# A change to a kernel

A Trainium2 kernel in raw Bass. Each change is traced through the code before it is run; then its result is given, and at the end why.

## The inputs

From the reference program:

~~~python
kernel_name = 'mk_cond_resid_d2_seqx_r8_1b612b'
_drawn_inputs = setup_inputs
def setup_inputs(seed: int=0):
    np.random.seed(seed)
    _w = jnp.asarray
    def _rec_inputs():
        import jax
        import jax.numpy as jnp
        _rk = jax.random.key(seed)
        x = -0.000125 + 0.9999 * jax.random.normal(jax.random.fold_in(_rk, 1), (64, 32, 512), jnp.float32)
        _lenS = 32 - jax.random.randint(jax.random.fold_in(_rk, 7), (64,), 0, max(1, 32 // 4) + 1, jnp.int32)
        _lenS2 = 32 - jax.random.randint(jax.random.fold_in(_rk, 8), (64,), 0, max(1, 32 // 4) + 1, jnp.int32)
        condB_codebook = -0.0625 + 0.715345 * jax.random.normal(jax.random.fold_in(_rk, 11), (64,), jnp.float32)
        itok_B_0_15 = jax.random.randint(jax.random.fold_in(_rk, 12), (64,), 0, 16, jnp.int32)
        return (x, condB_codebook, itok_B_0_15)
    x, condB_codebook, itok_B_0_15 = _rec_inputs()
    def _L0_cond_setup():
        import jax, jax.numpy as jnp
        import numpy as np
        GROUP = 128
        LORA_ALPHA = 32.0
        LORA_RANK = 64
        key = jax.random.key(seed)
        k1, k2, k3, k4 = jax.random.split(key, 4)
        O, I = (512, 512)
        x = jax.random.normal(k1, (4, 256, I), dtype=jnp.float32)
        weight = jax.random.normal(k2, (O, I), dtype=jnp.float32) * 0.02
        wg = weight.reshape(O, I // GROUP, GROUP)
        scale_log = jnp.log(jnp.clip(jnp.max(jnp.abs(wg), axis=2, keepdims=True), 1e-05))
        codebook = jnp.array([-1.0, -0.25, 0.0, 1.0], dtype=jnp.float32)
        lora_A = jax.random.normal(k3, (LORA_RANK, I), dtype=jnp.float32) * 0.02
        lora_B = jax.random.normal(k4, (O, LORA_RANK), dtype=jnp.float32) * 0.02
        return {'x': x, 'weight': weight, 'scale_log': scale_log, 'codebook': codebook, 'lora_A': lora_A, 'lora_B': lora_B}
    _L0_cond_all = _L0_cond_setup()
    _L0_cond_in = {k: v for k, v in _L0_cond_all.items() if k in ('weight', 'scale_log', 'lora_A', 'lora_B')}
    del _L0_cond_all
    def _L1_cond_setup():
        import jax, jax.numpy as jnp
        import numpy as np
        B, C, T = (64, 32, 512)
        S, D = (16, 32)
        key = jax.random.key(seed)
        k1, k2, k3 = jax.random.split(key, 3)
        x = jax.random.normal(k1, (B, C, T), dtype=jnp.float32)
        condition = jax.random.randint(k2, (B,), 0, S, dtype=jnp.int64)
        bound = float(np.sqrt(6.0 / C))
        weights = jax.random.uniform(k3, (S, C, D), dtype=jnp.float32, minval=-bound, maxval=bound)
        return {'x': x, 'condition': condition, 'weights': weights}
    _L1_cond_all = _L1_cond_setup()
    _L1_cond_in = {k: v for k, v in _L1_cond_all.items() if k in ('weights',)}
    del _L1_cond_all
    return {'x': x, 'condB_codebook': condB_codebook, 'itok_B_0_15': itok_B_0_15, 'L0_cond_weight': _L0_cond_in['weight'], 'L0_cond_scale_log': _L0_cond_in['scale_log'], 'L0_cond_lora_A': _L0_cond_in['lora_A'], 'L0_cond_lora_B': _L0_cond_in['lora_B'], 'L1_cond_weights': _L1_cond_in['weights']}
def setup_inputs(seed=0):
    import zlib
    import numpy as np
    out = dict(_drawn_inputs(seed))
    spreads = {}
    factors = {}
    for name, (base, spread) in spreads.items():
        noise = np.random.default_rng([zlib.crc32(name.encode()), seed]).standard_normal(out[name].shape)
        drawn = base * np.exp(spread * noise) if base else spread * noise
        out[name] = jnp.asarray(drawn.astype(out[name].dtype))
    for name, factor in factors.items():
        out[name] = (out[name] * factor).astype(out[name].dtype)
    return out
~~~

## The kernel

This version passes the check below.

~~~python
from contextlib import ExitStack
import concourse.bass as bass
from concourse import mybir
ALU = mybir.AluOpType
ACT = mybir.ActivationFunctionType
F32 = mybir.dt.float32
F32R = mybir.dt.float32r
I32 = mybir.dt.int32
AX_X = mybir.AxisListType.X
P = 128
BIG = 1.5e38
SLOTS = 8
LORA_SCALE = 32.0 / 64.0
LOG2E = 1.4426950408889634
LN2_HI = 0.693359375
LN2_LO = -2.12194440e-4
ROUND = 1.5 * 2.0 ** 23 + 127.0
EXP_COEFFS = [1 / 5040.0, 1 / 720.0, 1 / 120.0, 1 / 24.0, 1 / 6.0, 0.5, 1.0]
def build(nc, x, codebook, tokens, weight, scale_log, lora_a, lora_b, experts, out):
    B, C, T = x.shape
    O, I = weight.shape
    R = lora_a.shape[0]
    L = codebook.shape[0]
    G = scale_log.shape[1]
    NE = experts.shape[0]
    PB = P // C
    RT = B * C // P
    OC = O // P
    IC = I // P
    HALVES = 2
    HO = O // HALVES
    UH = OC // HALVES
    NB_OUT = 3
    STORES = ((4, 4, 4, 4), (4, 4, 4, 2, 1, 1))
    LT = 2
    SHARED_SLOT = SLOTS - 1
    POOL_ADD_AT = (9,11,13)
    POOL_SLOTS = (4, 3)
    PE_UNITS = 1
    KEEP_WARM = (8,0)
    WARM_UP = 10
    Z_FIRST = (15,0,1)
    EARLY = sum(Z_FIRST)
    LATE_HIGH = 11
    TURN_AT = (12,13)
    assert G == IC and T == I and L == 64
    x_rows = x.rearrange("b c t -> (b c) t").rearrange("(r p) t -> p r t", p=P)
    out_rows = out.rearrange("b c t -> (b c) t").rearrange("(r p) t -> p r t", p=P)
    picked_dram = nc.dram_tensor("picked_dram", (B, C * C), F32, kind="Internal").ap()
    with ExitStack() as ctx:
        def sb(name, shape, dt=F32):
            return ctx.enter_context(nc.sbuf_tensor(name, shape, dt))
        def bank(name, shape):
            return ctx.enter_context(nc.psum_tensor(name, shape, F32))
        def sem(name):
            return ctx.enter_context(nc.semaphore(name))
        x_sb = sb("x_sb", [P, RT, T])
        w_sb = sb("w_sb", [P, OC, I])
        la_sb = sb("la_sb", [R, I])
        lb_sb = sb("lb_sb", [P, OC, R])
        slog = sb("slog", [P, OC, G])
        cb_raw = sb("cb_raw", [P, L])
        tok_sb = sb("tok_sb", [B, 1], I32)
        picked = sb("picked", [B, C * C])
        blocks = sb("blocks", [P, RT, P])
        ident = sb("ident", [P, P])
        cb = sb("cb", [P, L])
        half_cb = sb("half_cb", [P, L])
        cbmax = sb("cbmax", [P, 2])
        tree = sb("tree", [P, L + 1])
        used = sb("used", [P, L])
        unused = sb("unused", [P, L])
        level = sb("level", [P, L])
        held = sb("held", [P, L + 1])
        step = sb("step", [P, L])
        step_up = sb("step_up", [P, L])
        key = sb("key", [P, L])
        match = sb("match", [P, SLOTS, L])
        junk = sb("junk", [P, L])
        top = sb("top", [P, SLOTS])
        top_step = sb("top_step", [P, SLOTS])
        base = sb("base", [P, 1])
        count = sb("count", [P, 1])
        count_i = sb("count_i", [P, 1], I32)
        warm_sb = sb("warm_sb", [P, 1])
        NSC = OC * G
        e_x = sb("e_x", [P, NSC])
        e_t = sb("e_t", [P, NSC])
        e_k = sb("e_k", [P, NSC])
        e_r = sb("e_r", [P, NSC])
        e_2k = sb("e_2k", [P, NSC])
        e_p = sb("e_p", [P, 2, NSC])
        scale = sb("scale", [P, OC, G])
        rscale = sb("rscale", [P, OC, G])
        scale_diag = sb("scale_diag", [P, PE_UNITS, G, P])
        lora_sb = sb("lora_sb", [P, I])
        HI = UH * I
        lbt = sb("lbt", [R, O])
        norm = sb("norm", [P, HI])
        jump = sb("jump", [P, SLOTS, HI])
        acc = sb("acc", [P, HI])
        diff = acc
        quant = w_sb
        m_hi = sb("m_hi", [P, IC, O], F32R)
        m_lo = sb("m_lo", [P, IC, O], F32R)
        z_hi = sb("z_hi", [P, RT, IC, P], F32R)
        z_lo = sb("z_lo", [P, RT, IC, P], F32R)
        z_sb = x_sb
        out_sb = x_sb
        delta_ps = bank("delta_ps", [P, UH, I])
        turn_ps = bank("turn_ps", [P, IC, P])
        z_ps = [bank(f"z_ps{i}", [P, IC, P]) for i in range(2)]
        out_ps = bank("out_ps", [P, NB_OUT, 512])
        out_bank = [out_ps[:, k].rearrange("p (i n) -> p i n", i=IC) for k in range(NB_OUT)]
        turn_bank = [turn_ps[:], out_bank[2], turn_ps[:], z_ps[0][:]]
        early_z = [z_ps[0][:], z_ps[1][:], out_bank[0], out_bank[1]]
        def pool_adds(h, s):
            return h * POOL_SLOTS[0] + s - 1
        def z_bank_no(r):
            return r % (4 if r < EARLY else 2)
        lora_in = sem("lora_in")
        slog_in = sem("slog_in")
        cb_in = sem("cb_in")
        tok_in = sem("tok_in")
        w_in = [sem(f"w_in{u}") for u in range(OC)]
        XD = RT // LT
        x_in = [sem(f"x_in{i}") for i in range(XD)]
        picked_in = sem("picked_in")
        gather_started = sem("gather_started")
        blocks_clear = sem("blocks_clear")
        picked_ready = sem("picked_ready")
        pool_step = sem("pool_step")
        ident_ready = sem("ident_ready")
        blocks_ready = sem("blocks_ready")
        lbt_turned = sem("lbt_turned")
        lbt_ready = sem("lbt_ready")
        delta_ready = sem("delta_ready")
        delta_used = sem("delta_used")
        lora_saved = sem("lora_saved")
        picked_out = sem("picked_out")
        scale_ready = sem("scale_ready")
        scale_diag_ready = sem("scale_diag_ready")
        top_matched = sem("top_matched")
        top_step_picked = sem("top_step_picked")
        jump_ready = sem("jump_ready")
        pool_sum_ready = sem("pool_sum_ready")
        quant_ready = sem("quant_ready")
        warm = sem("warm")
        z_copied = sem("z_copied")
        turned = sem("turned")
        m_hi_ready = sem("m_hi_ready")
        m_lo_ready = sem("m_lo_ready")
        z_ready = sem("z_ready")
        z_hi_ready = sem("z_hi_ready")
        z_lo_ready = sem("z_lo_ready")
        out_ready = sem("out_ready")
        out_copied = sem("out_copied")
        stored = sem("stored")
        dve_step = sem("dve_step")
        search_step = sem("search_step")
        block = ctx.enter_context(nc.Block())
        @block.sync
        def _(sp):
            sp.dma_start(tok_sb[:], tokens.rearrange("(b o) -> b o", o=1)).then_inc(tok_in, 16)
            sp.dma_start(slog[:], scale_log.rearrange("(u p) g one -> p u (g one)", p=P)).then_inc(slog_in, 16)
            sp.dma_start(lb_sb[:], lora_b.rearrange("(u p) r -> p u r", p=P)).then_inc(lora_in, 16)
            sp.dma_start(la_sb[:], lora_a).then_inc(lora_in, 16)
            def load_w(u):
                sp.dma_start(w_sb[:, u], weight[u * P:(u + 1) * P]).then_inc(w_in[u], 16)
            def load_x(i):
                rows = slice(i * LT, (i + 1) * LT)
                sp.dma_start(x_sb[:, rows], x_rows[:, rows]).then_inc(x_in[i], 16)
            sp.wait_ge(gather_started, 1)
            load_w(0)
            load_w(1)
            sp.wait_ge(picked_ready, 1)
            sp.dma_start(picked_dram, picked[:]).then_inc(picked_out, 16)
            load_x(0)
            sp.wait_ge(picked_out, 16)
            sp.wait_ge(blocks_clear, 1)
            for q in range(PB):
                sp.dma_start(blocks[q * C:(q + 1) * C, :, q * C:(q + 1) * C],
                             picked_dram.rearrange("(r q) (c d) -> q c r d", q=PB, c=C)[q]
                             ).then_inc(blocks_ready, 16)
            for i in range(1, XD):
                load_x(i)
                if i == XD // 2:
                    load_w(2)
                    load_w(3)
            sent = 0
            for h in range(HALVES):
                r = 0
                for k in STORES[h]:
                    sent += 1
                    sp.wait_ge(out_copied, h * RT + r + k)
                    sp.dma_start(out_rows[:, r:r + k, h * HO:(h + 1) * HO],
                                 out_sb[:, r:r + k, h * HO:(h + 1) * HO]).then_inc(stored, 16)
                    r += k
            sp.wait_ge(stored, 16 * sent)
        @block.gpsimd
        def _(pool):
            nc.gpsimd.memset(ident[:], 0.0).then_inc(pool_step, 1)
            pool.wait_ge(pool_step, 1)
            nc.gpsimd.affine_select(out=ident[:], in_=ident[:], compare_op=ALU.not_equal, fill=1.0, base=0,
                                    pattern=[[-1, P]], channel_multiplier=1).then_inc(ident_ready, 1)
            pool.wait_ge(tok_in, 16)
            nc.gpsimd.indirect_dma_start(picked[:], None, experts.rearrange("e c d -> e (c d)"),
                                         bass.IndirectOffsetOnAxis(ap=tok_sb[:, 0:1], axis=0),
                                         engine_sem=gather_started).then_inc(picked_in, 16)
            nc.gpsimd.memset(blocks[:], 0.0).then_inc(blocks_clear, 1)
            pool.wait_ge(picked_in, 16)
            diagonal = picked[:, 0:C * C:C + 1]
            nc.gpsimd.tensor_scalar(diagonal, diagonal, 1.0, None, ALU.add).then_inc(picked_ready, 1)
            pool.wait_ge(top_matched, 1)
            nc.gpsimd.tensor_tensor(match[:], match[:],
                                    step_up[:].rearrange("p (o l) -> p o l", o=1).broadcast_to([P, SLOTS, L]),
                                    ALU.mult).then_inc(top_step_picked, 1)
            def add_step(h, s):
                pool.wait_ge(jump_ready, h * (POOL_SLOTS[0] + 1) + s + 1)
                if s > 1:
                    pool.wait_ge(pool_sum_ready, pool_adds(h, s))
                place, cols = (s, slice(0, HI)) if s < POOL_SLOTS[h] else (SHARED_SLOT, slice(I, HI))
                nc.gpsimd.tensor_tensor(jump[:, 0, cols], jump[:, 0, cols], jump[:, place, cols], ALU.add
                                        ).then_inc(pool_sum_ready, 1)
            for s in range(1, POOL_SLOTS[0] + 1):
                add_step(0, s)
            for r in range(RT):
                pool.wait_ge(z_copied, r + 1)
                if r >= LATE_HIGH:
                    pool.wait_ge(z_hi_ready, r + 1)
                flat = z_hi[:, r].rearrange("p i n -> p (i n)")
                nc.gpsimd.tensor_tensor(z_lo[:, r].rearrange("p i n -> p (i n)"), z_sb[:, r],
                                        flat.bitcast(F32), ALU.subtract).then_inc(z_lo_ready, 1)
                if r in POOL_ADD_AT:
                    add_step(1, POOL_ADD_AT.index(r) + 1)
        @block.scalar
        def _(act):
            act.dma_start(cb_raw[:], codebook.rearrange("(o l) -> o l", o=1).broadcast_to([P, L])
                          ).then_inc(cb_in, 16)
            act.wait_ge(ident_ready, 1)
            nc.scalar.activation(warm_sb[:], ident[:, 0:1], ACT.Copy).then_inc(warm, 1)
            act.wait_ge(lbt_turned, 1)
            nc.scalar.activation(lbt[:], turn_ps[0:R].rearrange("p a b -> p (a b)"), ACT.Copy,
                                 scale=LORA_SCALE).then_inc(lbt_ready, 1)
            act.wait_ge(scale_ready, 1)
            for u in range(PE_UNITS):
                for g in range(G):
                    nc.scalar.activation(scale_diag[:, u, g], ident[:], ACT.Copy,
                                         scale=scale[:, u, g:g + 1]).then_inc(scale_diag_ready, 1)
            act.wait_ge(delta_ready, UH)
            act.wait_ge(delta_used, 1)
            nc.scalar.activation(lora_sb[:], delta_ps[:, 1], ACT.Copy).then_inc(lora_saved, 1)
            def high_z(r):
                act.wait_ge(z_ready, r + 1)
                bank = early_z[z_bank_no(r)]
                if r < LATE_HIGH:
                    nc.scalar.activation(z_hi[:, r], bank, ACT.Copy).then_inc(z_hi_ready, 1)
                nc.scalar.activation(z_sb[:, r], bank.rearrange("p i n -> p (i n)"), ACT.Copy
                                     ).then_inc(z_copied, 1)
            def late_high(r):
                act.wait_ge(z_copied, r + 1)
                nc.scalar.activation(z_hi[:, r].rearrange("p i n -> p (i n)"), z_sb[:, r], ACT.Copy
                                     ).then_inc(z_hi_ready, 1)
            def high_m(u):
                act.wait_ge(turned, u + 1)
                nc.scalar.activation(m_hi[:, :, u * P:(u + 1) * P], turn_bank[u], ACT.Copy).then_inc(m_hi_ready, 1)
            def copy_out(n):
                h, r = n // RT, n % RT
                act.wait_ge(out_ready, n + 1)
                nc.scalar.activation(out_sb[:, r, h * HO:(h + 1) * HO], out_ps[:, n % NB_OUT, 0:HO],
                                     ACT.Copy).then_inc(out_copied, 1)
            for u in range(UH):
                for r in range(sum(Z_FIRST[:u]), sum(Z_FIRST[:u + 1])):
                    high_z(r)
                high_m(u)
            for r in range(sum(Z_FIRST[:UH]), EARLY):
                high_z(r)
            for r in range(RT):
                if r + EARLY < RT:
                    high_z(r + EARLY)
                copy_out(r)
                if r + LATE_HIGH < RT:
                    late_high(r + LATE_HIGH)
                if r == TURN_AT[0]:
                    high_m(2)
                if r == TURN_AT[1]:
                    high_m(3)
            for n in range(RT, 2 * RT):
                copy_out(n)
        @block.tensor
        def _(pe):
            pe.wait_ge(ident_ready, 1)
            for _ in range(WARM_UP):
                nc.tensor.matmul(delta_ps[:, 0, 0:P], ident[:], ident[:], start=True, stop=True)
            pe.wait_ge(lora_in, 32)
            for u in range(OC):
                last = nc.tensor.transpose(turn_ps[0:R, u, :], lb_sb[:, u, :], ident[:])
            last.then_inc(lbt_turned, 1)
            def delta(u):
                if u == 0:
                    pe.wait_ge(lbt_ready, 1)
                if u == UH:
                    pe.wait_ge(delta_used, 1)
                if u == UH + 1:
                    pe.wait_ge(lora_saved, 1)
                nc.tensor.matmul(delta_ps[:, u % UH], lbt[:, u * P:(u + 1) * P], la_sb[:], start=True,
                                 stop=True).then_inc(delta_ready, 1)
            def make_z(r):
                pe.wait_ge(x_in[r // (RT // XD)], 16)
                if r == 0:
                    pe.wait_ge(blocks_ready, 16 * PB)
                before = [t for t in range(r) if z_bank_no(t) == z_bank_no(r)]
                if before:
                    pe.wait_ge(z_copied, before[-1] + 1)
                for i in range(IC):
                    last = nc.tensor.matmul(early_z[z_bank_no(r)][:, i, :], x_sb[:, r, i * P:(i + 1) * P], blocks[:, r, :],
                                            start=True, stop=True)
                last.then_inc(z_ready, 1)
            def turn(u):
                pe.wait_ge(quant_ready, u + 1)
                if u == 0:
                    pe.wait_ge(scale_diag_ready, PE_UNITS * G)
                if u == 2:
                    pe.wait_ge(m_lo_ready, 1)
                if u == 3:
                    pe.wait_ge(z_copied, RT)
                own = slice(u * P, (u + 1) * P)
                for i in range(IC):
                    chunk = slice(i * P, (i + 1) * P)
                    if u >= PE_UNITS:
                        last = nc.tensor.transpose(turn_bank[u][:, i, :], quant[:, u, chunk], ident[:])
                        continue
                    nc.tensor.matmul(turn_bank[u][:, i, :], quant[:, u, chunk], scale_diag[:, u, i], start=True, stop=False)
                    if i == u:
                        nc.tensor.matmul(turn_bank[u][:, i, :], ident[:], ident[:], start=False, stop=False)
                    last = nc.tensor.matmul(turn_bank[u][:, i, :], la_sb[:, chunk], lbt[:, own], start=False, stop=True)
                last.then_inc(turned, 1)
            def product(n):
                h, r = n // RT, n % RT
                if r == 0:
                    pe.wait_ge(m_hi_ready, (h + 1) * UH)
                    pe.wait_ge(m_lo_ready, (h + 1) * UH)
                if h == 0:
                    pe.wait_ge(z_hi_ready, r + 1)
                    pe.wait_ge(z_lo_ready, r + 1)
                    before = [t for t in range(EARLY) if z_bank_no(t) == 2 + n]
                    if before:
                        pe.wait_ge(z_copied, before[-1] + 1)
                if n >= NB_OUT:
                    pe.wait_ge(out_copied, n - NB_OUT + 1)
                dst = out_ps[:, n % NB_OUT, 0:HO]
                cols = slice(h * HO, (h + 1) * HO)
                k = 0
                for i in range(IC):
                    for zz, mm in ((z_lo, m_hi), (z_hi, m_lo), (z_hi, m_hi)):
                        last = nc.tensor.matmul(dst, zz[:, r, i, :], mm[:, i, cols], start=(k == 0),
                                                stop=(k == 3 * IC - 1))
                        k += 1
                last.then_inc(out_ready, 1)
            delta(0)
            delta(1)
            for _ in range(KEEP_WARM[0]):
                nc.tensor.matmul(out_ps[:, 2, 0:P], ident[:], ident[:], start=True, stop=True)
            delta(2)
            delta(3)
            for _ in range(KEEP_WARM[1]):
                nc.tensor.matmul(out_ps[:, 2, 0:P], ident[:], ident[:], start=True, stop=True)
            make_z(0)
            for r in range(1, Z_FIRST[0]):
                make_z(r)
            turn(0)
            for r in range(Z_FIRST[0], sum(Z_FIRST[:2])):
                make_z(r)
            turn(1)
            for r in range(sum(Z_FIRST[:UH]), EARLY):
                make_z(r)
            for r in range(RT):
                if r + EARLY < RT:
                    make_z(r + EARLY)
                product(r)
                if r == TURN_AT[0]:
                    turn(2)
                if r == TURN_AT[1]:
                    turn(3)
            for n in range(RT, 2 * RT):
                product(n)
        @block.vector
        def _(dve):
            done = [0]
            def run(ins):
                done[0] += 1
                ins.then_inc(dve_step, 1)
                return done[0]
            def need(n):
                dve.wait_ge(dve_step, n)
            V = nc.vector
            dve.wait_ge(slog_in, 16)
            s_in = slog[:].rearrange("p u g -> p (u g)")
            a = run(V.tensor_scalar(e_x[:], s_in, -87.0, 88.0, ALU.max, ALU.min))
            dve.wait_ge(cb_in, 16)
            b = run(V.tensor_reduce(cbmax[:, 0:1], cb_raw[:], AX_X, ALU.max, apply_absolute_value=True))
            need(a)
            a = run(V.tensor_scalar(e_t[:], e_x[:], LOG2E, ROUND, ALU.mult, ALU.add))
            need(b)
            b = run(V.tensor_scalar(cbmax[:, 1:2], cbmax[:, 0:1], 1e-8, None, ALU.max))
            need(a)
            a = run(V.tensor_scalar(e_k[:], e_t[:], ROUND, None, ALU.subtract))
            need(b)
            b = run(V.reciprocal(cbmax[:, 0:1], cbmax[:, 1:2]))
            need(a)
            a = run(V.scalar_tensor_tensor(e_r[:], e_k[:], -LN2_HI, e_x[:], ALU.mult, ALU.add))
            need(b)
            b = run(V.tensor_scalar(cb[:], cb_raw[:], cbmax[:, 0:1], None, ALU.mult))
            need(a)
            a = run(V.scalar_tensor_tensor(e_r[:], e_k[:], -LN2_LO, e_r[:], ALU.mult, ALU.add))
            need(b)
            b = run(V.tensor_scalar(half_cb[:], cb[:], 0.5, None, ALU.mult))
            run(V.tensor_scalar(e_2k[:].bitcast(I32), e_t[:].bitcast(I32), 23, None, ALU.logical_shift_left))
            run(V.memset(tree[:, 0:1], -BIG))
            run(V.memset(tree[:, L:L + 1], BIG))
            run(V.memset(held[:, 0:1], 0.0))
            need(b)
            b = run(V.tensor_tensor(tree[:, 1:L], half_cb[:, 0:L - 1], half_cb[:, 1:L], ALU.add))
            need(a)
            a = run(V.tensor_scalar(e_p[:, 0], e_r[:], EXP_COEFFS[0], None, ALU.mult))
            n_exp = 1
            s = L // 4
            while s >= 1:
                nodes, low, high = tree[:, s:L:2 * s], tree[:, 0:L:2 * s], tree[:, 2 * s:L + 1:2 * s]
                need(b)
                b = run(V.tensor_tensor(nodes, nodes, low, ALU.max))
                need(a)
                a = run(V.scalar_tensor_tensor(e_p[:, n_exp % 2], e_p[:, (n_exp - 1) % 2], EXP_COEFFS[n_exp],
                                               e_r[:], ALU.add, ALU.mult))
                n_exp += 1
                need(b)
                b = run(V.tensor_tensor(nodes, nodes, high, ALU.min))
                s //= 2
            while n_exp < len(EXP_COEFFS):
                need(a)
                a = run(V.scalar_tensor_tensor(e_p[:, n_exp % 2], e_p[:, (n_exp - 1) % 2], EXP_COEFFS[n_exp],
                                               e_r[:], ALU.add, ALU.mult))
                n_exp += 1
            need(b)
            b = run(V.tensor_tensor(used[:], tree[:, 0:L], tree[:, 1:L + 1], ALU.is_lt))
            need(a)
            scale_flat = scale[:].rearrange("p u g -> p (u g)")
            a = run(V.scalar_tensor_tensor(scale_flat, e_p[:, (n_exp - 1) % 2], 1.0, e_2k[:], ALU.add, ALU.mult))
            need(b)
            b = run(V.tensor_scalar(unused[:], used[:], -1.0, 1.0, ALU.mult, ALU.add))
            b2 = run(V.tensor_tensor(level[:], used[:], cb[:], ALU.mult))
            k1 = run(V.tensor_scalar(key[:], used[:], 2 * BIG, -BIG, ALU.mult, ALU.add))
            need(a)
            a = run(V.reciprocal(rscale[:].rearrange("p u g -> p (u g)"), scale_flat))
            dve.sem_inc(scale_ready, 1)
            need(b2)
            b = run(V.tensor_tensor_scan(held[:, 1:L + 1], unused[:], level[:], 0.0, ALU.mult, ALU.add))
            need(k1)
            k1 = run(V.tensor_tensor(key[:], key[:], tree[:, 0:L], ALU.min))
            need(b)
            b = run(V.tensor_tensor(step[:], held[:, 1:L + 1], held[:, 0:L], ALU.subtract))
            need(k1)
            k1 = run(V.max(top[:], key[:]))
            need(b)
            b = run(V.scalar_tensor_tensor(step_up[:], tree[:, 0:L], -BIG, step[:], ALU.is_gt, ALU.mult))
            run(V.scalar_tensor_tensor(junk[:], tree[:, 0:L], -BIG, step[:], ALU.is_equal, ALU.mult,
                                       accum_out=base[:]))
            c = run(V.tensor_reduce(count[:], used[:], AX_X, ALU.add))
            delta_flat = delta_ps[:].rearrange("p u i -> p (u i)")
            used_levels = []
            def half_of_w(h):
                return w_sb[:, h * UH:(h + 1) * UH].rearrange("p u i -> p (u i)")
            def by_scale(flat):
                return flat.rearrange("p (k i) -> p k i", i=I // G)
            def of_groups(scales, h):
                one = scales[:, h * UH:(h + 1) * UH].rearrange("p u (g o) -> p (u g) o", o=1)
                return one.broadcast_to([P, UH * G, I // G])
            def add_lora(h):
                for u in range(h * UH, (h + 1) * UH):
                    dve.wait_ge(w_in[u], 16)
                dve.wait_ge(delta_ready, (h + 1) * UH)
                return run(V.tensor_tensor(half_of_w(h), half_of_w(h), delta_flat, ALU.add))
            def normalize(h, lora_added):
                need(lora_added)
                if h == 0:
                    dve.sem_inc(delta_used, 1)
                return run(V.tensor_tensor(by_scale(norm[:]), by_scale(half_of_w(h)), of_groups(rscale, h),
                                           ALU.mult))
            def quantize(h, normalized):
                need(normalized)
                def step_over(s):
                    return V.tensor_scalar(jump[:, s], norm[:], top[:, s:s + 1], top_step[:, s:s + 1],
                                           ALU.is_gt, ALU.mult)
                for s in range(POOL_SLOTS[h]):
                    step_over(s).then_inc(jump_ready, 1)
                mine = range(POOL_SLOTS[h], SLOTS)
                j = {s: run(step_over(s)) for s in mine[0:3]}
                need(j[mine[1]])
                a = run(V.scalar_tensor_tensor(acc[:], jump[:, mine[0]], base[:, 0:1], jump[:, mine[1]],
                                               ALU.add, ALU.add))
                for s in mine[2:]:
                    if s + 1 in mine:
                        j[s + 1] = run(step_over(s + 1))
                    need(max(j[s], a))
                    cols = slice(0, HI)
                    if s == SHARED_SLOT:
                        dve.sem_inc(jump_ready, 1)
                        cols = slice(0, I)
                    a = run(V.tensor_tensor(acc[:, cols], acc[:, cols], jump[:, s, cols], ALU.add))
                if h == 0:
                    need(levels_counted)
                    used_levels.append(dve.value_load(count_i[0:1, 0:1], min_val=1, max_val=L))
                with dve.If(used_levels[0] > SLOTS + 1):
                    need(a)
                    dve.wait_ge(pool_sum_ready, pool_adds(h, POOL_SLOTS[h] + 1))
                    first = h * (2 * L + 2)
                    V.memset(acc[:], 0.0).then_inc(search_step, 1)
                    with dve.Fori(0, L) as k:
                        V.tensor_scalar(jump[:, 1], norm[:], tree[:, bass.ds(k, 1)], step[:, bass.ds(k, 1)],
                                        ALU.is_gt, ALU.mult).then_inc(search_step, 1)
                        dve.wait_ge(search_step, k * 2 + (first + 2))
                        V.tensor_tensor(acc[:], acc[:], jump[:, 1], ALU.add).then_inc(search_step, 1)
                        dve.wait_ge(search_step, k * 2 + (first + 3))
                    V.memset(jump[:, 0], 0.0).then_inc(search_step, 1)
                    dve.wait_ge(search_step, first + 2 * L + 2)
                need(a)
                for v in range(UH):
                    u = h * UH + v
                    cols = slice(v * I, (v + 1) * I)
                    dve.wait_ge(pool_sum_ready, pool_adds(h, POOL_SLOTS[h] + v))
                    n = run(V.tensor_tensor(acc[:, cols], acc[:, cols], jump[:, 0, cols], ALU.add))
                    need(n)
                    n = run(V.tensor_tensor(diff[:, cols], acc[:, cols], norm[:, cols], ALU.subtract))
                    need(n)
                    if u < PE_UNITS:
                        V.tensor_tensor(quant[:, u], diff[:, cols], norm[:, cols], ALU.add).then_inc(quant_ready, 1)
                        continue
                    n = run(V.tensor_tensor(acc[:, cols], diff[:, cols], norm[:, cols], ALU.add))
                    need(n)
                    lora = lora_sb[:] if u == 1 else delta_ps[:, v]
                    if u == 1:
                        dve.wait_ge(lora_saved, 1)
                    for g in range(G):
                        group = slice(g * P, (g + 1) * P)
                        n = run(V.scalar_tensor_tensor(quant[:, u, group], acc[:, v * I + g * P:v * I + (g + 1) * P],
                                                       scale[:, u, g:g + 1], lora[:, group],
                                                       ALU.mult, ALU.add))
                    need(n)
                    own = quant[:, u, u * P:(u + 1) * P]
                    V.tensor_tensor(own, own, ident[:], ALU.add).then_inc(quant_ready, 1)
            def low_m(u):
                dve.wait_ge(m_hi_ready, u + 1)
                cols = slice(u * P, (u + 1) * P)
                V.tensor_tensor(m_lo[:, :, cols], turn_bank[u], m_hi[:, :, cols].bitcast(F32),
                                ALU.subtract).then_inc(m_lo_ready, 1)
            need(c)
            levels_counted = run(V.tensor_copy(count_i[:], count[:]))
            need(max(k1, b))
            V.tensor_tensor(match[:], top[:].rearrange("p (s o) -> p s o", o=1).broadcast_to([P, SLOTS, L]),
                            key[:].rearrange("p (o l) -> p o l", o=1).broadcast_to([P, SLOTS, L]),
                            ALU.is_equal).then_inc(top_matched, 1)
            lora_added = add_lora(0)
            normalized = normalize(0, lora_added)
            dve.wait_ge(top_step_picked, 1)
            slots_known = run(V.tensor_reduce(top_step[:], match[:], AX_X, ALU.add))
            need(slots_known)
            quantize(0, normalized)
            low_m(0)
            low_m(1)
            quantize(1, normalize(1, add_lora(1)))
            low_m(2)
            low_m(3)
INPUTS = ["x", "condB_codebook", "itok_B_0_15", "L0_cond_weight", "L0_cond_scale_log", "L0_cond_lora_A",
          "L0_cond_lora_B", "L1_cond_weights"]
def kernel(**inputs):
    import numpy as np
    import concourse.bacc as bacc
    from concourse.bass_utils import run_bass_kernel_spmd
    nc = bacc.Bacc("TRN2", target_bir_lowering=False, num_devices=1)
    arrays, args = {}, []
    for name in INPUTS:
        a = np.ascontiguousarray(inputs[name])
        arrays[f"in_{name}"] = a
        args.append(nc.dram_tensor(f"in_{name}", a.shape, mybir.dt.from_np(a.dtype), kind="ExternalInput").ap())
    shape = inputs["x"].shape
    args.append(nc.dram_tensor("out_0", shape, F32, kind="ExternalOutput").ap())
    build(nc, *args)
    r = run_bass_kernel_spmd(nc, [arrays], core_ids=[0])
    return r.results[0]["out_0"]
~~~

## The check

Each version is built for the chip and then run in the instruction-level simulator with its race detector on. The run must end, and the outputs must be finite and agree with the reference within bounds. A version can fail by a data race, a semaphore race, a deadlock, NaN or inf, wrong values, a read of memory that it has not written, or a refusal by the build. The simulator fills memory that was never written with NaN and refuses most reads of bytes that still belong to an earlier tile.

## Change 1, to the kernel above

~~~diff
--- before.py
+++ after.py
@@ -41,8 +41,9 @@
     WARM_UP = 10
     Z_FIRST = (15,0,1)
     EARLY = sum(Z_FIRST)
+    M_PARTS = (slice(0, 2), slice(2, 4))
     LATE_HIGH = 11
-    TURN_AT = (12,13)
+    TURN_AT = (12,14)
     assert G == IC and T == I and L == 64
     x_rows = x.rearrange("b c t -> (b c) t").rearrange("(r p) t -> p r t", p=P)
     out_rows = out.rearrange("b c t -> (b c) t").rearrange("(r p) t -> p r t", p=P)
@@ -321,7 +322,7 @@
                 if u == 0:
                     pe.wait_ge(scale_diag_ready, PE_UNITS * G)
                 if u == 2:
-                    pe.wait_ge(m_lo_ready, 1)
+                    pe.wait_ge(m_lo_ready, len(M_PARTS))
                 if u == 3:
                     pe.wait_ge(z_copied, RT)
                 own = slice(u * P, (u + 1) * P)
@@ -337,9 +338,6 @@
                 last.then_inc(turned, 1)
             def product(n):
                 h, r = n // RT, n % RT
-                if r == 0:
-                    pe.wait_ge(m_hi_ready, (h + 1) * UH)
-                    pe.wait_ge(m_lo_ready, (h + 1) * UH)
                 if h == 0:
                     pe.wait_ge(z_hi_ready, r + 1)
                     pe.wait_ge(z_lo_ready, r + 1)
@@ -352,6 +350,9 @@
                 cols = slice(h * HO, (h + 1) * HO)
                 k = 0
                 for i in range(IC):
+                    for k_part, part in enumerate(M_PARTS):
+                        if r == 0 and i == part.start:
+                            pe.wait_ge(m_lo_ready, ((h + 1) * UH - 1) * len(M_PARTS) + k_part + 1)
                     for zz, mm in ((z_lo, m_hi), (z_hi, m_lo), (z_hi, m_hi)):
                         last = nc.tensor.matmul(dst, zz[:, r, i, :], mm[:, i, cols], start=(k == 0),
                                                 stop=(k == 3 * IC - 1))
@@ -551,8 +552,9 @@
             def low_m(u):
                 dve.wait_ge(m_hi_ready, u + 1)
                 cols = slice(u * P, (u + 1) * P)
-                V.tensor_tensor(m_lo[:, :, cols], turn_bank[u], m_hi[:, :, cols].bitcast(F32),
-                                ALU.subtract).then_inc(m_lo_ready, 1)
+                for part in M_PARTS:
+                    V.tensor_tensor(m_lo[:, part, cols], turn_bank[u][:, part], m_hi[:, part, cols].bitcast(F32),
+                                    ALU.subtract).then_inc(m_lo_ready, 1)
             need(c)
             levels_counted = run(V.tensor_copy(count_i[:], count[:]))
             need(max(k1, b))
~~~

### Trace

1. The hunks, in order.
- New constant `M_PARTS = (slice(0, 2), slice(2, 4))`; `TURN_AT` goes from (12,13) to (12,14). This moves `turn(3)` on PE and `high_m(3)` on ACT; touches `turn_bank[3]` = `z_ps[0]`, `turned`, `m_hi_ready`.
- `turn(2)` waits `m_lo_ready` >= 2 instead of 1; bank `turn_ps`.
- `product` loses both `r == 0` waits, on `m_hi_ready` and `m_lo_ready`.
- `product` gains `m_lo_ready` waits inside the `i` loop, at `r == 0`, `i` = 0 and 2.
- `low_m(u)` becomes two subtracts, each [128, 2, 128], each incrementing `m_lo_ready`.

2. Constants. B=64, C=32, P=128, so RT=16; OC=IC=4, UH=2, HO=256, EARLY=16, NB_OUT=3. `r + EARLY < RT` never holds, so all 16 `make_z` run before the product loop.

3. New counts of `m_lo_ready`. Only DVE increments it, in `low_m`, and the Trainium skill page "PSUM — Partial Sum Buffer" states that the VectorE queue is strict FIFO and that an increment attached to an engine instruction fires on completion.
- 1, 2: `low_m(0)`, chunks 0:2 then 2:4, columns 0:128, from `turn_ps`.
- 3, 4: `low_m(1)`, columns 128:256, from `out_bank[2]`.
- 5, 6: `low_m(2)`, columns 256:384, from `turn_ps`.
- 7, 8: `low_m(3)`, columns 384:512, from `z_ps[0]`.
Each value names one instruction, so no wait can be met by two different increments.

4. Does `turn(2)` overwrite `turn_ps` too early? Readers of the `turn(0)` result are `high_m(0)` on ACT and both halves of `low_m(0)`. Value 2 is the second half. `high_m(0)` lies behind `dve.wait_ge(m_hi_ready, u + 1)` at the top of `low_m(0)`. `pe.wait_ge(m_lo_ready, len(M_PARTS))` covers all three, and by then PE has already waited for 4 in `product(0)`.

5. The new waits by hand: `((h + 1) * UH - 1) * 2 + k_part + 1`.
- n=0 (h=0): i=0 waits 3; i=2 waits 4.
- n=16 (h=1): i=0 waits 7; i=2 waits 8.
- i=1, i=3 and every r > 0: no wait; they follow the earlier waits in the PE stream.
Is `m_lo[:, i, cols]` written in time? n=0, i=0,1 read columns 0:256 of chunks 0,1, written by increments 1 and 3. i=2,3 need 2 and 4. n=16, i=0,1 read columns 256:512, written by 5 and 7; i=2,3 need 6 and 8. Each read sits behind the matching value. The maximum waited for is 8, which is reached.

6. The removed `m_hi_ready` wait. Is `m_hi` still ordered before the matmuls? Value 3 comes from `low_m(1)`, which starts after `dve.wait_ge(m_hi_ready, 2)`, the completion of `high_m(1)`; value 7 follows `m_hi_ready` >= 4. `high_m(u)` writes all four chunks, `m_hi[:, :, u * P:(u + 1) * P]`, in one instruction. The chain ACT, DVE, PE holds through two semaphores for both halves.

7. New overlap in PSUM, first half. After value 3, PE runs i=0,1 of `product(0)` into `out_ps[:, 0, 0:256]` while DVE still reads `out_bank[2][:, 2:4]`. Is that one bank? Sizes per partition: `delta_ps` 2×512×4 = 4096 bytes, `turn_ps` 2048, each `z_ps` 2048, `out_ps` 3×2048; total 16384 bytes, eight banks exactly, every tensor a whole number of banks. `out_ps[:, 0]` and `out_ps[:, 2]` are 4096 bytes apart, so they are different banks. The same PSUM page names the collision unit as bank × quadrant, with different banks running clean. The first product write to bank index 2 is `product(2)`, issued after the wait for 4 at i=2 of `product(0)`. That wait also covers `high_m(1)` reading the same bank.

8. New overlap, second half. After value 7, `product(16)` writes `out_ps[:, 1]` (16 % 3 = 1), guarded by `out_copied` >= 14, while DVE reads `z_ps[0][:, 2:4]`. These are separate tensors and banks. No PE write reaches `z_ps[0]` after `turn(3)`. SBUF side: DVE writes `m_lo[:, 2:4, 384:512]` while PE reads `m_lo[:, 0:2, 256:512]`; the chunk index separates the bytes.

9. A wait now falls inside an open accumulation group (`start=(k == 0)`, wait at k=6). Can another `start=True` matmul clear that bank's bits meanwhile? PE issues nothing between k=5 and k=6 but the wait, and only PE changes the bits. k still runs 0..11 with `stop` at 11, so the sums are unchanged.

10. The two halves of `low_m` as neighbours on DVE. They write disjoint chunks of `m_lo` and read `turn_bank[u]` and `m_hi`, neither written by DVE. Both read one bank from one engine, which is no two-engine collision; ACT's read ended before `m_hi_ready`. Each has one PSUM input and one SBUF input, starts at partition 0, and slices only a free dimension: offset 2×128×4 = 1024 bytes in PSUM, 2×512×4 = 4096 bytes in `m_hi`. Together the parts cover chunks 0..3. The next DVE work, `add_lora(1)`, touches `w_sb[:, 2:4]` and `delta_ps`, neither shared with them.

11. `TURN_AT[1] = 14`: can it deadlock? PE order: `product(12)`, `turn(2)`, `product(13)`, `product(14)`, `turn(3)`, `product(15)`, `product(16)`. ACT order: `copy_out(12)`, `high_m(2)`, `copy_out(13)`, `copy_out(14)`, `high_m(3)`, `copy_out(15)`.
- `product(13)`, `(14)` need `z_lo_ready` 14, 15 and `out_copied` 11, 12.
- Pool reaches r=13, then `add_step(1, 3)` waits `jump_ready` >= 9; the first half gives 4+1 = 5 and `quantize(1)` gives 6, 7, 8 and then 9 at the shared slot. `quantize(1)` follows `low_m(1)`, which needs only `turn(1)` and `high_m(1)`. So `z_lo_ready` 15 does not depend on `turn(3)`.
- `z_hi_ready` 12..16 comes from `late_high(11..15)` after `copy_out(0..4)`.
- `turn(3)` needs `quant_ready` 4 and `z_copied` 16; `quantize(1)` needs `pool_sum_ready` up to `pool_adds(1, 4)` = 7, given at Pool r=13, and precedes `low_m(2)`.
- `high_m(3)` waits `turned` >= 4, issued just after `product(14)`. `product(15)` needs `out_copied` 13, given before `high_m(2)`.
- `product(16)` waits 7 and 8 from `low_m(3)`, which needs `high_m(3)`, which needs `copy_out(14)` and `turn(3)`, both earlier on PE. No cycle forms.

12. Does the later `turn(3)` race? It writes `z_ps[0]` after `pe.wait_ge(z_copied, RT)`, which covers ACT's last reads of that bank, and reads `quant[:, 3]` after `quant_ready` >= 4. Its readers wait on `turned` >= 4 and `m_hi_ready` >= 4. Nothing rewrites `w_sb[:, 3]` afterwards. The stores and `out_sb` writes keep their waits.

13. Weighing. No space grows, every new count matches its producer, and no fault was found. The riskiest new access is the PE write to `out_ps[:, 0]` while DVE still reads `out_bank[2][:, 2:4]`, followed by `product(2)` reusing that bank. The bank spacing closes the first and the wait for `m_lo_ready` >= 4 at i=2 of `product(0)` closes the second. Next in risk is `m_hi`, now ordered only through `dve.wait_ge(m_hi_ready, u + 1)`. The version is expected to pass.

Verdict before the run: it passes the check (chance of passing: 92 in 100).

### Result

The version passed the check.

## Why change 1 passed

A near version failed with a data race:

~~~text
PsumBankConflict: PSUM bank conflict (core 0): DVE READ(turn_ps) and the earlier Activation READ(turn_ps) both use PSUM bank 2, partitions 0-31, and nothing orders them: the earlier instruction is Activation instruction #36 and engine DVE is only synchronized with Activation instructions through #35.
Prior Instruction I-228 : ACT Activation out=[dt.float32r@m_hi_set+1024:[[2048, 128], [512, 2], [1, 128]]] in=[dt.float32@turn_ps_set+256:[[512, 128], [1, 256]], 0, 1, 0] func=ActivationFunctionType.Copy  update:S[m_hi_ready]++1
[cut]
~~~

From that version to this one:

~~~diff
--- before.py
+++ after.py
@@ -265,7 +265,5 @@
             def high_m(u):
                 act.wait_ge(turned, u + 1)
-                for part in M_PARTS:
-                    nc.scalar.activation(m_hi[:, part, u * P:(u + 1) * P], turn_bank[u][:, part], ACT.Copy
-                                         ).then_inc(m_hi_ready, 1)
+                nc.scalar.activation(m_hi[:, :, u * P:(u + 1) * P], turn_bank[u], ACT.Copy).then_inc(m_hi_ready, 1)
             def copy_out(n):
                 h, r = n // RT, n % RT
@@ -553,7 +551,7 @@
                     V.tensor_tensor(own, own, ident[:], ALU.add).then_inc(quant_ready, 1)
             def low_m(u):
+                dve.wait_ge(m_hi_ready, u + 1)
                 cols = slice(u * P, (u + 1) * P)
-                for k, part in enumerate(M_PARTS):
-                    dve.wait_ge(m_hi_ready, u * len(M_PARTS) + k + 1)
+                for part in M_PARTS:
                     V.tensor_tensor(m_lo[:, part, cols], turn_bank[u][:, part], m_hi[:, part, cols].bitcast(F32),
                                     ALU.subtract).then_inc(m_lo_ready, 1)
~~~

The change splits `low_m(u)` into two reads of `turn_bank[u]`, a bank that ACT also reads in `high_m(u)`. The deciding rule comes from the Trainium skill page "PSUM — Partial Sum Buffer": two engines on one bank × quadrant at once collide, reads against reads and disjoint columns included. The message agrees with it.

Here `high_m(u)` is one activation over all four chunks. `dve.wait_ge(m_hi_ready, u + 1)` stands before both subtracts, so ACT has left the bank before DVE enters it.

The near version split `high_m` too and waited `u * len(M_PARTS) + k + 1`. For u=0, k=0 that is 1, the first copy only. I-228 reads `turn_ps_set+256` and writes `m_hi_set+1024`. In elements these are 2×128 and 2×512, so it is the second copy of `high_m(0)`, chunks 2:4. The DVE instruction is cut from the message; it is likely the first subtract of `low_m(0)`, which reads chunks 0:2 of the same bank 2. The bytes differ, but the bank is shared.

The same wait carries `m_hi` to PE now that `product` no longer waits on `m_hi_ready`: `m_lo_ready` 3 and 7 follow `m_hi_ready` 2 and 4. The wait for 4 at i=2 of `product(0)` frees `out_ps[:, 2]` for `product(2)`. A run on the chip: not run.

The trace in hindsight. One phrase is false: step 11 ends by placing `copy_out(14)` and `turn(3)` "both earlier on PE", but `copy_out(14)` runs on ACT. What stands earlier on PE is `product(14)`, which it waits for, so the finding of no cycle still holds.

Step 10 decided it with "ACT's read ended before `m_hi_ready`", and step 6 noted that `high_m(u)` is one instruction. The counts hold on recount: waits 3, 4, 7, 8; 16384 bytes of PSUM; `jump_ready` 9; `pool_adds(1, 4)` = 7.

Step 7 inferred bank placement from tensor sizes. The message puts `turn_ps` in bank 2, which fits the two banks of `delta_ps` before it.

Step 13 ranked PE against DVE as the riskiest pair and cited the `m_hi_ready` wait only for `m_hi`. The near version broke on ACT against DVE at that wait. The pass settles, for the simulator, the wait inside the accumulation group and `TURN_AT[1] = 14`.

To carry over. When a PSUM read is split into parts by column or chunk, check that the wait before the first part covers every earlier access another engine makes to that whole bank, in the same quadrants. Covering only the bytes that part needs is not enough, since two reads from different engines also collide.
